# A change to a kernel

A Trainium2 kernel in raw Bass. Each change is traced through the code before it is run; then its result is given, and at the end why.

## The inputs

From the reference program:

~~~python
kernel_name = 'mk_adaln_ffn_d1_seqx_r4_c4f3bc'
~~~

The reference program's inputs, by name, type and shape:

~~~text
x: float32 [8, 256, 512]
cond_2048: float32 [8, 512]
L0_cond_W_ih: float32 [512, 1536]
L0_cond_W_hh: float32 [512, 1536]
L0_cond_b_ih: float32 [1536]
L0_cond_b_hh: float32 [1536]
L0_ffn_w_gate: float32 [512, 8]
L0_ffn_w_gate_up: float32 [8, 512, 512]
L0_ffn_w_down: float32 [8, 256, 512]
L0_ffn_w_sh_gate_up: float32 [512, 2048]
L0_ffn_w_sh_down: float32 [1024, 512]
~~~

## The kernel

This version passes the check below. Parts that the changes do not touch are left out, as marked.

~~~python
from contextlib import ExitStack
import numpy as np
import concourse.bass as bass
from concourse import mybir
ALU = mybir.AluOpType
ACT = mybir.ActivationFunctionType
AX = mybir.AxisListType
F32 = mybir.dt.float32
F16 = mybir.dt.float16
U32 = mybir.dt.uint32
U8 = mybir.dt.uint8
P = 128
B, T, D = 8, 256, 512
KC = 4
E = 8
TB = 32
NBLK = T // TB
N = TB * B
SUB = 16
CH = 2048
NCHUNK = 24
# ... lines 22 to 32 stand in the diff
        self.q = {k: [] for k in ("pe", "dve", "act", "sp")}
        self.count = {}
        self.sems = {}
    def sem(self, name):
        self.sems[name] = self.ctx.enter_context(self.nc.semaphore(name))
        self.count[name] = 0
        return name
    def op(self, eng, fn, waits=(), post=None, by=1):
        if post is not None:
            self.count[post] += by
        self.q[eng].append((tuple(w for w in waits if w is not None), fn, post, by))
        return (post, self.count[post]) if post is not None else None
    def play(self, eng, e):
        met = {}
        for waits, fn, post, by in self.q[eng]:
            need = {}
            for s, v in waits:
                need[s] = max(need.get(s, 0), v)
# ... lines 51 to 54 left out
            ins = fn(e)
            if post is not None:
                ins.then_inc(self.sems[post], by)
def adaln_ffn(nc, x, h0, wih, whh, bih, bhh, wr, wgu, wd, ident, iota, y):
    with ExitStack() as ctx:
        f = Flow(nc, ctx)
        def psum(name):
            return ctx.enter_context(nc.psum_tensor(name, [P, 512], F32))
        arena = ctx.enter_context(nc.sbuf_tensor("arena", [P, 212800], U8))
        gi_d = nc.dram_tensor("gi_scratch", [NBLK, P, 12, N], F32)
        def view(off, n, dt):
            size = 2 if dt == F16 else 4
            return arena[:, off:off + n * size].bitcast(dt)
        psG = psum("psG")
        psM = psum("psM")
        psU = [psum("psU0"), psum("psU1")]
        psD = [psum(f"psD{i}") for i in range(4)]
# ... lines 72 to 79 stand in the diff
            return view(slot * CH, n * 512, F32)
        def half(slot, part):
            return view(slot * CH + part * 1024, 512, F16)
        hb = [view(U0 + 4096 * k, 2048, F16).rearrange("p (s c n) -> p s c n", s=2, c=KC) for k in range(2)]
        gi = [view(U0 + 8192 + 6144 * k, 1536, F32).rearrange("p (f n) -> p f n", f=12) for k in range(2)]
        xy = view(U0 + 20480, 1024, F32).rearrange("p (c n) -> p c n", c=KC)
        X = [view(o, 256, F32) for o in (U0 + 24576, U0 + 25600, 86 * CH)]
        AH = [view(o, 512, F16).rearrange("p (s n) -> p s n", s=2) for o in (U0 + 26624, U0 + 27648, 86 * CH + 1024)]
        g0 = U0 + 28672
        Tt = view(g0, 384, F32).rearrange("p (f m) -> p f m", f=12)
        g0 += 1536
        Hs, zh, mm, qq, ww, nn, zc, nc1 = [view(g0 + 128 * k, 32, F32) for k in range(8)]
        g0 += 1024
        c0 = U0 + 31232
        idf = view(c0, 128, F32)
        idh = view(c0 + 512, 128, F16)
        sc = view(c0 + 768, 32, F32)
        iot = view(c0 + 896, 8, F32)
        bi = view(c0 + 928, 12, F32)
        bh = view(c0 + 976, 12, F32)
        bs = view(c0 + 1024, 12, F32)
        bhn = view(c0 + 1072, 32, F32)
        wr_raw = view(c0 + 1200, 32, F32)
        wr_h = view(c0 + 1328, 64, F16).rearrange("p (s n) -> p s n", s=2)
        h0f = view(c0 + 1456, 32, F32)
        hst = [view(c0 + 1584 + 128 * k, 64, F16).rearrange("p (c s n) -> p c s n", s=2, c=KC) for k in range(2)]
        mx = view(c0 + 1840, 64, F32)
        gcol = view(c0 + 2096, 16, F32)
        rt = view(c0 + 2160, 128, F32)
        cmb = view(c0 + 2672, 32, F16).rearrange("p (t s e) -> p t s e", t=2, s=2)
# ... lines 110 to 120 stand in the diff
        def pv(fn, *waits):
            return f.op("dve", fn, waits, "prep_v")
        def pa(fn, *waits):
            return f.op("act", fn, waits, "prep_a")
        def col(k):
            return sc[:, k:k + 1]
# ... lines 127 to 143 stand in the diff
            return pa(lambda e: e.activation(in_, in_, ACT.Abs, accum_out=out), *waits)
        def spread(k0, nk, *dep):
            v = f.op("pe", lambda e: e.matmul(psM[0:nk, 0:128], gcol[:, k0:k0 + nk], idf[:, :], start=True, stop=True),
                     (*dep, v_a), "prep_p")
            v = pv(lambda e: e.tensor_reduce(mx[0:nk, 40:41], psM[0:nk, 0:128], AX.X, ALU.max), v)
            v = f.op("pe", lambda e: e.matmul(psM[:, 0:nk], mx[0:nk, 40:41].broadcast_to([nk, 128]), idf[0:nk, 0:nk],
                                              start=True, stop=True), (v,), "prep_p")
            return pv(lambda e: e.tensor_scalar(sc[:, k0:k0 + nk], psM[:, 0:nk], 2.0 ** -40, None, ALU.max), v)
        def floors(k0, nk, v):
            bits = sc[:, k0:k0 + nk].bitcast(U32)
            v = pv(lambda e: e.tensor_scalar(bits, bits, 0x7F800000, None, ALU.bitwise_and), v)
            v = pv(lambda e: e.reciprocal(sc[:, 8 + k0:8 + k0 + nk], sc[:, k0:k0 + nk]), v)
            return pv(lambda e: e.tensor_scalar(sc[:, 8 + k0:8 + k0 + nk], sc[:, 8 + k0:8 + k0 + nk],
                                                2.0 ** 14, None, ALU.mult), v)
        def prod(out, a, b, k, v):
# ... lines 159 to 176 stand in the diff
            v = pa(lambda e: e.activation(hi, src, ACT.Copy, scale=scale), dep, *free)
            return pv(lambda e: e.scalar_tensor_tensor(out=lo, in0=src, scalar=scale, in1=hi,
                                                       op0=ALU.mult, op1=ALU.subtract), v)
        def split_row(base, n, scale, dep, v):
            old = [v] * SHIFT
# ... lines 182 to 229 stand in the diff
                yield None
            for fc in range(12):
                n = 12 * p + fc
                ps = gi_ps[n % 6][:, 0:N]
                while n >= 6 and n - 6 not in v_ev:
                    yield None
                for c in range(KC):
                    for i, (px, pw) in enumerate(PROD):
                        w_ap = half(W_IH + c * 3 + fc // 4, pw)[:, (fc % 4) * 128:(fc % 4) * 128 + 128]
                        x_ap = half(XP[p % 2] + c // 2, px)[:, (c % 2) * 256:(c % 2) * 256 + 256]
                        st, sp_ = (c == 0 and i == 0), (c == KC - 1 and i == 2)
                        r = f.op("pe", lambda e, ps=ps, w_ap=w_ap, x_ap=x_ap, st=st, sp_=sp_:
                                 e.matmul(ps, w_ap, x_ap, start=st, stop=sp_),
# ... lines 243 to 264 stand in the diff
        def load_gi(s, free):
            off = (s * SUB * B) % N
            p = (s * SUB * B) // N
# ... lines 268 to 317 stand in the diff
        whv = [[view((W_HH + c * 3) * CH, 3 * 1024, F16)
# ... lines 319 to 324 stand in the diff
        def step_pe(t):
            prev = hst[(t + 1) % 2]
            first = True
            for c in range(KC):
                for part in range(2):
                    for j in range(4):
                        w_ap = whv[c][part][:, :, :, 32 * j:32 * j + 32]
                        l_ap = prev[:, c].rearrange("p s n -> p (s n)")
                        o_ap = psG[32 * j:32 * j + 16, 0:384]
                        fin = c == KC - 1 and part == 1 and j == 3
                        r = f.op("pe", lambda e, o_ap=o_ap, l_ap=l_ap, w_ap=w_ap, c=c, part=part, j=j:
                                 e.matmul(o_ap, l_ap, w_ap, start=(c == 0 and part == 0), stop=(c == KC - 1 and part == 1),
                                          tile_position=(0, 32 * j)),
                                 (state["lo"], v_hhs, v_psg) if first else (), "gru_p" if fin else None)
# ... lines 339 to 357 stand in the diff
                     s_z)
            w_ = gv(lambda e: e.scalar_tensor_tensor(out=c3(ww), in0=c3(qq), scalar=0.5, in1=gt[:, 4:8, :],
                                                     op0=ALU.mult, op1=ALU.add), q_)
            s_n = ga(lambda e: e.activation(nn, ww, ACT.Tanh, scale=col(C_TN)), w_)
            zh_ = gv(lambda e: e.scalar_tensor_tensor(out=zh, in0=Uz, scalar=1.0, in1=Hs, op0=ALU.add, op1=ALU.mult),
                     state["H"])
            m_ = gv(lambda e: e.tensor_tensor(mm, zc, nn, ALU.mult), s_n, zc_)
            while act_now:
                act_now.pop(0)()
            h_ = gv(lambda e: e.scalar_tensor_tensor(out=Hs, in0=zh, scalar=0.5, in1=mm, op0=ALU.mult, op1=ALU.add), m_)
            hi_ = gv(lambda e: e.scalar_tensor_tensor(out=new[:, :, 0], in0=c3(zh), scalar=0.5, in1=c3(mm),
                                                      op0=ALU.mult, op1=ALU.add))
            lo_ = gv(lambda e: e.tensor_tensor(new[:, :, 1], c3(Hs), new[:, :, 0], ALU.subtract), hi_)
            state["H"], state["lo"] = h_, lo_
            dst = hb[b % 2][:, :, :, tl * B:tl * B + B].rearrange("p s c n -> p c s n")
            state["kept"] = ga(lambda e: e.activation(dst, new, ACT.Copy), lo_, v_hb_free.get(b - 2))
            if (t + 1) % SUB == 0 and s + 2 < T // SUB:
                load_gi(s + 2, w_)
        v_u_free = [None, None]
        v_x_free = [None] * 3
        v_ah_free = [None] * 3
        v_cb_free = [None]
        v_cmb_free = [None]
        v_d_free = [None] * 4
        turn = [0]
        finished = [-1]
        def fv(fn, *w):
            return f.op("dve", fn, w, "ffn_v")
# ... lines 386 to 396 stand in the diff
                        v_lg = mm_(psM[:, tc * 8:tc * 8 + 8], hh[:, ph, c, tc * 128:tc * 128 + 128],
                                   wr_h[:, pw, c * 8:c * 8 + 8], st, sp_,
# ... lines 399 to 429 stand in the diff
                for k, o in enumerate(TC):
                    vp = fv(lambda e, k=k, o=o: e.tensor_scalar(pr[:, o], pr[:, o], sm[:, 8 + k:9 + k], CB,
                                                                ALU.mult, ALU.mult), v)
                for k, o in enumerate(TC):
                    v = fv(lambda e, k=k, o=o: e.scalar_tensor_tensor(
# ... lines 435 to 452 stand in the diff
                            route[e_] = r
                            v_cmb_free[0] = r
                        yield 60.0
            def unit_gu(n_, i):
                k = turn[0] % 2
                if i < 16:
                    cols = ((4 + i // 2, (i % 2) * 128), (4 + i // 2, 256 + (i % 2) * 128))
                else:
                    s = i - 16
                    cols = ((2 * (s // 4), (s % 4) * 128), (2 * (s // 4) + 1, (s % 4) * 128))
                for gu, (e_, o) in enumerate(cols):
                    while e_ not in v_gs:
                        yield None
                    for c in range(KC):
# ... lines 467 to 481 stand in the diff
                                  ("prep_a", f.count["prep_a"]))
                def up():
                    if "a" not in got:
                        gate()
                        act_now.remove(gate)
                    v = fv(lambda e: e.scalar_tensor_tensor(out=t_, in0=t_, scalar=1.0, in1=g,
                                                            op0=ALU.add, op1=ALU.mult), got["a"])
                    if late_dve:
                        late_dve.pop(0)()
                    al = A_RT if i < 16 else A_SH
                    v = fv(lambda e: e.scalar_tensor_tensor(out=t_, in0=t_, scalar=al, in1=u,
# ... lines 493 to 499 stand in the diff
                def low():
                    v = fv(lambda e: e.tensor_tensor(a_[:, 1], t_, a_[:, 0], ALU.subtract), got["hi"])
                    v_x_free[x_] = v
                    done[n_] = (v, x_)
                act_now.append(gate)
                ew.append(up)
            def unit_down(n_, i):
                while n_ not in done or (n_, i) and (i - 16) % 24 not in v_ds:
                    yield None
                v, k = done[n_]
                d_ = (i - 16) % 24
                for hc in range(4):
# ... lines 512 to 530 stand in the diff
            for n_, i in enumerate(order):
                r = yield from unit_gu(n_, i)
                if n_ == 23:
                    v_hb_free[b] = r
                if i >= 16:
                    elementwise(n_, i, r)
                if n_ > 1:
                    yield from unit_down(n_ - 2, order[n_ - 2])
                if i < 16:
                    if i % 2 == 0:
                        while "v" not in route or (n_ - 1 not in done and not late_ok(n_ - 1)):
                            yield None
                        yield from unit_cb(i)
                    elementwise(n_, i, r)
            yield from unit_down(22, order[22])
            yield from unit_down(23, order[23])
            while finished[0] != b:
                yield None
        def late_ok(n_):
            return not ew
        def do_work(budget):
            if ew:
                ew.pop(0)()
                budget -= 1700
# ... lines 555 to 564 stand in the diff
        def fill(budget):
            while budget > 0:
                if current[0] is None:
                    if not blocks:
                        return
                    current[0] = blocks.pop(0)
                    begun.add(len(begun) - NBLK + 1)
                c = next(current[0], "end")
                if c == "end":
                    current[0] = None
                    continue
                if c is None:
                    return
                budget -= c
        v_gi_read = []
        for _ in input_gates(0):
            while act_now:
                act_now.pop(0)()
        while act_now:
# ... lines 584 to 611 stand in the diff
            do_work(2500.0)
        block = ctx.enter_context(nc.Block())
# ... lines 614 to 620 stand in the diff
            f.play("pe", e)
        @block.vector
        def _(e):
            f.play("dve", e)
        @block.scalar
        def _(e):
            f.play("act", e)
def kernel(x, cond_2048, L0_cond_W_ih, L0_cond_W_hh, L0_cond_b_ih, L0_cond_b_hh, L0_ffn_w_gate,
# ... lines 629 to 635 left out
    arrays = {
        "x": c(np.asarray(x).transpose(2, 1, 0).reshape(4, 128, 8, 256).transpose(1, 2, 0, 3).reshape(128, 8192)),
        "h0": c(rows(np.asarray(cond_2048).T).reshape(128, 32)),
        "wih": c(rows(L0_cond_W_ih).reshape(128, 4, 3, 512)[:, :, [0, 2, 1]].reshape(128, 6144)),
# ... lines 640 to 657 left out
    got = r.results[0]["y"]
    return c(got.reshape(128, 8, 4, 32, 8).transpose(4, 1, 3, 2, 0).reshape(8, 256, 512))
~~~

## The check

Each version is built for the chip and then run in the instruction-level simulator with its race detector on. The run must end, and the outputs must be finite and agree with the reference within bounds. A version can fail by a data race, a semaphore race, a deadlock, NaN or inf, wrong values, a read of memory that it has not written, or a refusal by the build. The simulator fills memory that was never written with NaN and refuses most reads of bytes that still belong to an earlier tile.

## Change 1, to the kernel above

~~~diff
--- before.py
+++ after.py
@@ -22,11 +22,14 @@
 A_SH = 2.0 ** -64
 A_RT = 2.0 ** -74
 CB = 1024.0
-QUOTA = 3000.0
+QUOTA = 4300.0
+WINDOW_0 = 3000.0
 WINDOW = 2000.0
-PRE_MAX = 12
-QUOTA_F = 3050.0
+PRE_MAX = 8
+QUOTA_F = 3150.0
 CATCH_UP = 3600.0
+NEV = 4
+BLOCKS = [(32 * k, 32) for k in range(7)] + [(224, 16), (240, 16)]
 class Flow:
     def __init__(self, nc, ctx):
         self.nc, self.ctx = nc, ctx
@@ -72,8 +75,8 @@
         SHIFT = 2
         W_HH, W_GU, W_D = 0, 12, 60
         W_IH = 60 + SHIFT
-        XP = [W_IH + 12 + SHIFT + 3 * k for k in range(2)]
-        EV = XP[1] + 3
+        XP = [W_IH + 12 + SHIFT + 4 * k for k in range(2)]
+        EV = XP[1] + 4
         XALL = W_GU + SHIFT + 32
         U0 = 87 * CH
         def raw(slot, n):
@@ -110,11 +113,11 @@
         idx = view(c0 + 2736, 16, U32)
         Uv = view(c0 + 2800, 96, F32)
         assert c0 + 3184 <= 212800 and g0 <= c0
-        for n_ in ("ld_a", "ld_x", "ld_ih", "ld_hh", "ld_gu0", "ld_gu1", "ld_gu2", "ld_gu3", "ld_d", "ld_gi0",
+        for n_ in ("ld_a", "ld_x0", "ld_x1", "ld_x2", "ld_x3", "ld_ih0", "ld_ih1", "ld_hh0", "ld_hh1", "ld_gu0", "ld_gu1", "ld_gu2", "ld_gu3", "ld_d0", "ld_d1", "ld_d2", "ld_d3", "ld_gi0",
                    "ld_gi1", "ld_xy", "ld_xp0", "ld_xp1", "st_y", "prep_v", "prep_a", "prep_p", "gi_p", "gi_a",
                    "gru_p", "gru_v", "gru_a", "ffn_p", "ffn_v", "ffn_a"):
             f.sem(n_)
-        for k in range(8):
+        for k in range(NEV):
             f.sem(f"st_gi{k}")
         def ld(out, in_, post, *waits):
             return f.op("sp", lambda e: e.dma_start(out, in_), waits, post, 16)
@@ -127,17 +130,19 @@
         (PX, PIH, PHH, PR, PH, PGU, PD) = range(7)
         SX, SIH, SHH, SR, SH_, SGU, SD = range(8, 15)
         (C_SH, C_TR, C_TN, C_GI, C_NC1, C_IR, C_MIR, C_TG, C_OUT, C_T0, C_T1) = range(16, 27)
-        v_ih = [ld(raw(W_IH + SHIFT + 6 * q, 6), wih[:, 3072 * q:3072 * (q + 1)], "ld_ih") for q in range(2)][-1]
-        v_x = ld(raw(XALL, 16), x, "ld_x")
-        v_hh = ld(raw(W_HH + SHIFT, 12), whh, "ld_hh")
-        for out, src in ((idf, ident), (iot, iota), (bi, bih), (bh, bhh), (wr_raw, wr), (h0f, h0)):
-            v_a = ld(out, src, "ld_a")
+        def piece(w, dst, n, k, sem, *waits):
+            return ld(raw(dst + n * k, n), w[:, 512 * n * k:512 * n * (k + 1)], sem, *waits)
+        v_ihl = [piece(wih, W_IH + SHIFT, 6, q, f"ld_ih{q}") for q in range(2)]
+        for out, src in ((idf, ident), (h0f, h0), (wr_raw, wr), (iot, iota), (bi, bih), (bh, bhh)):
+            v_a = f.op("act", lambda e, out=out, src=src: e.dma_start(out, src), (), "ld_a", 16)
+        v_xl = [piece(x, XALL, 4, q, f"ld_x{q}") for q in range(4)]
         v_xp, v_xs, v_gi_piece, v_st = {}, {}, {}, {}
         def load_xp(p):
-            v_xp[p] = ld(raw(XP[p % 2] + 1, 2), x[:, 1024 * p:1024 * (p + 1)], f"ld_xp{p % 2}", v_gi_piece.get(p - 2))
+            v_xp[p] = ld(raw(XP[p % 2] + SHIFT, 2), x[:, 1024 * p:1024 * (p + 1)], f"ld_xp{p % 2}", v_gi_piece.get(p - 2))
         load_xp(0)
+        v_hhl = [piece(whh, W_HH + SHIFT, 6, q, f"ld_hh{q}") for q in range(2)]
         load_xp(1)
-        v_gu = [ld(raw(W_GU + SHIFT + 12 * q, 12), wgu[:, 6144 * q:6144 * (q + 1)], f"ld_gu{q}") for q in range(2)]
+        v_gu = [piece(wgu, W_GU + SHIFT, 12, q, f"ld_gu{q}") for q in range(2)]
         def rowmax(out, in_, *waits):
             return pv(lambda e: e.tensor_reduce(out, in_, AX.X, ALU.max, apply_absolute_value=True), *waits)
         def rowsum(out, in_, *waits):
@@ -159,18 +164,17 @@
             return pv(lambda e: e.scalar_tensor_tensor(out=col(out), in0=col(a), scalar=k, in1=col(b),
                                                        op0=ALU.mult, op1=ALU.mult), v)
         for k in range(4):
-            v_xsum = rowsum(mx[:, k:k + 1], raw(XALL + 4 * k, 4), v_x)
-        v_gu += [ld(raw(W_GU + SHIFT + 12 * q, 12), wgu[:, 6144 * q:6144 * (q + 1)], f"ld_gu{q}", v_xsum)
-                 for q in range(2, 4)]
+            v_xsum = rowsum(mx[:, k:k + 1], raw(XALL + 4 * k, 4), v_xl[k])
+        v_gu += [piece(wgu, W_GU + SHIFT, 12, q, f"ld_gu{q}", v_xsum) for q in range(2, 4)]
         v_psg = pv(lambda e: e.memset(psG[:, :], 0.0))
-        rowmax(gcol[:, PIH:PIH + 1], raw(W_IH + SHIFT, 12), v_ih)
-        rowmax(gcol[:, PHH:PHH + 1], raw(W_HH + SHIFT, 12), v_hh)
         rowmax(gcol[:, PR:PR + 1], wr_raw, v_a)
         rowmax(gcol[:, PH:PH + 1], h0f, v_a)
+        for q in range(2):
+            v = rowmax(mx[:, 8 + q:9 + q], raw(W_IH + SHIFT + 6 * q, 6), v_ihl[q])
+        v = rowmax(gcol[:, PIH:PIH + 1], mx[:, 8:10], v)
         v = rowmax(gcol[:, PX:PX + 1], mx[:, 0:4], v_xsum)
-        v = spread(0, 5, v)
-        v = pv(lambda e: e.tensor_scalar(col(PH), col(PH), 1.0, None, ALU.max), v)
-        v_sc = v = floors(0, 5, v)
+        v = spread(0, 2, v)
+        v_sc = floors(0, 2, v)
         def split(dst, shift, scale, dep, *free):
             src = raw(dst + shift, 1)
             hi, lo = half(dst, 0), half(dst, 1)
@@ -182,48 +186,70 @@
             for k in range(n):
                 old.append(split(base + k, SHIFT, scale, dep, old[-SHIFT]))
             return old[-1]
-        def split_xp(p):
-            v = v_sc
-            for k in range(2):
-                v = split(XP[p % 2] + k, 1, col(SX), v_xp[p], v, v_gi_piece.get(p - 2))
-            v_xs[p] = v
-        split_xp(0)
-        v_ihs = split_row(W_IH, 12, col(SIH), v_ih, v_sc)
-        v = prod(C_SH, SHH, SH_, 1.0, v_sc)
-        v = prod(C_TN, PHH, PH, 2.0 ** -28, v)
-        v = pv(lambda e: e.tensor_scalar(col(C_TR), col(C_TN), 0.5, None, ALU.mult), v)
-        v = prod(C_T0, PX, PIH, 2.0 ** -28, v)
-        v = prod(C_GI, C_T0, C_SH, 1.0, v)
-        v = prod(C_IR, PR, PH, 2.0 ** -28, v)
-        v = prod(C_MIR, PR, PH, -(2.0 ** -28), v)
-        v = pv(lambda e: e.tensor_tensor(bs[:, 0:12], bi[:, 0:12], bh[:, 0:12], ALU.add), v)
+        for k in range(2):
+            v_xs[0] = split(XP[0] + k, SHIFT, col(SX), v_xp[0], v_sc)
+        v_ihs = split_row(W_IH, 12, col(SIH), v_ihl[1], v_sc)
+        for q in range(2):
+            v = rowmax(mx[:, 10 + q:11 + q], raw(W_HH + SHIFT + 6 * q, 6), v_hhl[q])
+        v = rowmax(gcol[:, PHH:PHH + 1], mx[:, 10:12], v)
+        v = spread(2, 3, v)
+        v = pv(lambda e: e.tensor_scalar(col(PH), col(PH), 1.0, None, ALU.max), v)
+        v_s2 = v = floors(2, 3, v)
+        v_cs = prod(C_SH, SHH, SH_, 1.0, v)
+        v_tn = prod(C_TN, PHH, PH, 2.0 ** -28, v)
+        v_t0 = prod(C_T0, PX, PIH, 2.0 ** -28, v)
+        prod(C_IR, PR, PH, 2.0 ** -28, v)
+        prod(C_MIR, PR, PH, -(2.0 ** -28), v)
+        v = pv(lambda e: e.tensor_tensor(bs[:, 0:12], bi[:, 0:12], bh[:, 0:12], ALU.add), v_a)
+        prod(C_GI, C_T0, C_SH, 1.0, v_t0)
+        pv(lambda e: e.tensor_scalar(col(C_TR), col(C_TN), 0.5, None, ALU.mult), v_tn)
         v = pv(lambda e: e.tensor_copy(bs[:, 4:8], bi[:, 4:8]), v)
-        v = pv(lambda e: e.tensor_scalar(bs, bs, col(C_SH), None, ALU.mult), v)
-        v_bias = v
-        split_xp(1)
-        v_hhs = split_row(W_HH, 12, col(SHH), v_hh, v_sc)
-        v = pv(lambda e: e.tensor_scalar(bh, bh, col(C_SH), None, ALU.mult), v_bias)
+        v = pv(lambda e: e.tensor_scalar(bh, bh, col(C_SH), None, ALU.mult), v)
+        v_bias = pv(lambda e: e.tensor_scalar(bs, bs, col(C_SH), None, ALU.mult), v)
+        v_hhs = split_row(W_HH, 12, col(SHH), v_hhl[1], v_s2)
         c3 = lambda a: a.rearrange("p (c b) -> p c b", b=B)
-        for b in range(B):
-            v = pv(lambda e, b=b: e.tensor_copy(c3(bhn)[:, :, b], bh[:, 4:8]), v)
-        v = pv(lambda e: e.tensor_copy(idh, idf), v_a)
         h03 = c3(h0f)
-        v = pv(lambda e: e.tensor_scalar(hst[1][:, :, 0], h03, col(SH_), None, ALU.mult), v)
-        v = pv(lambda e: e.scalar_tensor_tensor(out=hst[1][:, :, 1], in0=h03, scalar=col(SH_), in1=hst[1][:, :, 0],
-                                                op0=ALU.mult, op1=ALU.subtract), v)
-        v = pv(lambda e: e.tensor_scalar(Hs, h0f, col(SH_), None, ALU.mult), v)
-        v = pv(lambda e: e.memset(nc1, -0.5), v)
-        v = pv(lambda e: e.tensor_scalar(nc1, nc1, col(SH_), None, ALU.mult), v)
-        v = pv(lambda e: e.tensor_scalar(wr_h[:, 0], wr_raw, col(SR), None, ALU.mult), v)
+        pv(lambda e: e.tensor_copy(c3(bhn), bh[:, 4:8].rearrange("p (c o) -> p c o", o=1).broadcast_to([P, KC, B])), v_bias)
+        v = pv(lambda e: e.tensor_scalar(hst[1][:, :, 0], h03, col(SH_), None, ALU.mult), v_s2)
+        vn = pv(lambda e: e.memset(nc1, -0.5))
+        pv(lambda e: e.tensor_scalar(Hs, h0f, col(SH_), None, ALU.mult))
+        pv(lambda e: e.scalar_tensor_tensor(out=hst[1][:, :, 1], in0=h03, scalar=col(SH_), in1=hst[1][:, :, 0],
+                                            op0=ALU.mult, op1=ALU.subtract), v)
+        pv(lambda e: e.tensor_scalar(nc1, nc1, col(SH_), None, ALU.mult), vn)
+        v = pv(lambda e: e.tensor_scalar(wr_h[:, 0], wr_raw, col(SR), None, ALU.mult), v_s2)
+        pv(lambda e: e.tensor_copy(idh, idf), v_a)
         v_small = pv(lambda e: e.scalar_tensor_tensor(out=wr_h[:, 1], in0=wr_raw, scalar=col(SR), in1=wr_h[:, 0],
                                                       op0=ALU.mult, op1=ALU.subtract), v)
+        class Splits:
+            def __init__(self, base, n, scale, dep, start, done):
+                self.base, self.n, self.scale, self.dep, self.done = base, n, scale, dep, done
+                self.low = [start] * SHIFT
+                self.high = []
+            def ahead(self):
+                k = len(self.high)
+                if k < self.n and k < len(self.low):
+                    src, hi = raw(self.base + SHIFT + k, 1), half(self.base + k, 0)
+                    self.high.append(pa(lambda e: e.activation(hi, src, ACT.Copy, scale=self.scale),
+                                        self.dep(k), self.low[k]))
+                    return True
+            def follow(self):
+                k = len(self.low) - SHIFT
+                src = raw(self.base + SHIFT + k, 1)
+                hi, lo = half(self.base + k, 0), half(self.base + k, 1)
+                self.low.append(pv(lambda e: e.scalar_tensor_tensor(out=lo, in0=src, scalar=self.scale, in1=hi,
+                                                                    op0=ALU.mult, op1=ALU.subtract), self.high[k]))
+                self.done(k, self.low[-1])
+            def ready(self):
+                return len(self.low) - SHIFT < len(self.high)
+            def over(self):
+                return len(self.low) - SHIFT == self.n
         PROD = ((0, 0), (0, 1), (1, 0))
         act_now = []
         late_dve = []
         ew = []
         work = []
         gi_ps = [psU[0], psU[1], *psD]
-        ev = [view(EV * CH + 1024 * k, 256, F32) for k in range(8)]
+        ev = [view(EV * CH + 1024 * k, 256, F32) for k in range(NEV)]
         v_ev, v_evs = {}, {}
         def input_gates(p):
             while p not in v_xs:
@@ -243,22 +269,24 @@
                                  (v_ihs, v_xs[p], v_ev.get(n - 6)) if st else (), "gi_p" if sp_ else None)
                         yield 109.0
                 def evacuate(n=n, fc=fc, ps=ps, r=r):
-                    v_ev[n] = f.op("act", lambda e: e.activation(ev[n % 8], ps, ACT.Identity, bias=bs[:, fc:fc + 1],
+                    v_ev[n] = f.op("act", lambda e: e.activation(ev[n % NEV], ps, ACT.Identity, bias=bs[:, fc:fc + 1],
                                                                  scale=col(C_GI)),
-                                   (r, v_bias, v_evs.get(n - 8)), "gi_a")
-                    v_evs[n] = ld(gi_d[p, :, fc, :], ev[n % 8], f"st_gi{n % 8}", v_ev[n])
+                                   (r, v_bias, v_evs.get(n - NEV)), "gi_a")
+                    v_evs[n] = ld(gi_d[p, :, fc, :], ev[n % NEV], f"st_gi{n % NEV}", v_ev[n])
                     v_st.setdefault(p, []).append(v_evs[n])
                 act_now.append(evacuate)
             v_gi_piece[p] = r
             if p + 2 < NBLK:
                 load_xp(p + 2)
-                work.insert(0, (1500, lambda: split_xp(p + 2)))
+                split_x(p + 2)
             if p == NBLK - 1:
                 while len(v_st.get(p, ())) < 12:
                     yield None
                 stored = [w for q in v_st.values() for w in q]
+                while not v_gus:
+                    yield None
                 for q in range(4):
-                    v_d.append(ld(raw(W_D + SHIFT + 6 * q, 6), wd[:, 3072 * q:3072 * (q + 1)], "ld_d", r, *v_gus, *stored))
+                    v_d.append(piece(wd, W_D + SHIFT, 6, q, f"ld_d{q}", r, *v_gus, *stored))
                 load_xy(0)
         v_d, v_gus, v_gs, v_ds = [], [], {}, {}
         v_gil, v_xyl, v_xys = {}, {}, {}
@@ -268,50 +296,59 @@
             assert len(v_st[p]) == 12
             v_gil[s] = ld(gi[s % 2], gi_d[p, :, :, off:off + SUB * B], f"ld_gi{s % 2}", *v_st[p], free)
         def load_xy(b):
-            v_xyl[b] = ld(xy, x[:, 1024 * b:1024 * (b + 1)].rearrange("p (c n) -> p c n", c=KC), "ld_xy", v_xys.get(b - 1))
+            v_xyl[b] = ld(xy[:, :, 0:BLOCKS[b][1] * B], of_tokens(x, b), "ld_xy", v_xys.get(b - 1))
+        def of_tokens(a, b):
+            t0, nt = BLOCKS[b]
+            q, o = t0 // TB, (t0 % TB) * B
+            return a[:, 1024 * q:1024 * (q + 1)].rearrange("p (c n) -> p c n", c=KC)[:, :, o:o + nt * B]
         def max_gu(k):
             v_mgu.append(rowmax(mx[:, k:k + 1], raw(W_GU + SHIFT + 2 * k, 2), v_gu[k // 6]))
         v_mgu = []
+        splits = []
+        def split_x(p):
+            def done(k, v):
+                if k == 1:
+                    v_xs[p] = v
+            splits.insert(0, Splits(XP[p % 2], 2, col(SX), lambda k: v_xp[p], v_gi_piece.get(p - 2), done))
+        def stages(k0, last, then):
+            got = {}
+            def s1():
+                v = rowmax(gcol[:, k0:k0 + 1], mx[:, 0:24], last())
+                got["p"] = f.op("pe", lambda e: e.matmul(psM[0:1, 0:128], gcol[:, k0:k0 + 1], idf[:, :],
+                                                         start=True, stop=True), (v, v_a), "prep_p")
+            def s2():
+                v = pv(lambda e: e.tensor_reduce(mx[0:1, 40:41], psM[0:1, 0:128], AX.X, ALU.max), got["p"])
+                got["p"] = f.op("pe", lambda e: e.matmul(psM[:, 0:1], mx[0:1, 40:41].broadcast_to([1, 128]), idf[0:1, 0:1],
+                                                         start=True, stop=True), (v,), "prep_p")
+            def s3():
+                v = pv(lambda e: e.tensor_scalar(sc[:, k0:k0 + 1], psM[:, 0:1], 2.0 ** -40, None, ALU.max), got["p"])
+                then(floors(k0, 1, v))
+            work.extend([(300, s1), (300, s2), (1200, s3)])
         def prep_gu():
             for k in range(PRE_MAX, 24):
                 work.append((1150, lambda k=k: max_gu(k)))
-            state_ = {}
-            def scale():
-                v = rowmax(gcol[:, PGU:PGU + 1], mx[:, 0:24], v_mgu[-1])
-                v = spread(PGU, 1, v)
-                v = floors(PGU, 1, v)
-                state_["old"] = [prod(C_TG, PGU, PH, 2.0 ** -29, v)] * SHIFT
-            work.append((2500, scale))
+            def done(k, v):
+                if k % 4 == 3:
+                    v_gs[k // 4] = v
+                if k == 47:
+                    v_gus.append(v)
+            def then(v):
+                v = prod(C_TG, PGU, PH, 2.0 ** -29, v)
+                splits.append(Splits(W_GU, 48, col(SGU), lambda k: v_gu[k // 12], v, done))
+            stages(PGU, lambda: v_mgu[-1], then)
+        def prep_down():
+            bound = [None]
             def one(k):
-                old = state_["old"]
-                old.append(split(W_GU + k, SHIFT, col(SGU), v_gu[k // 12], old[-SHIFT]))
-                if k % 4 == 3:
-                    v_gs[k // 4] = old[-1]
-                if k == 47:
-                    v_gus.append(old[-1])
-            for k in range(48):
-                work.append((640, lambda k=k: one(k)))
-        def prep_down():
-            state_ = {}
-            def bound(k):
-                state_["b"] = pa(lambda e: e.activation(raw(W_D, 1), raw(W_D + SHIFT + k, 1), ACT.Abs,
-                                                        accum_out=mx[:, k:k + 1]), v_d[-1], state_.get("b"))
+                bound[0] = pa(lambda e: e.activation(raw(W_D, 1), raw(W_D + SHIFT + k, 1), ACT.Abs,
+                                                     accum_out=mx[:, k:k + 1]), v_d[k // 6], bound[0])
             for k in range(24):
-                work.append((600, lambda k=k: bound(k)))
-            def scale():
-                v = rowmax(gcol[:, PD:PD + 1], mx[:, 0:24], state_["b"])
-                v = spread(PD, 1, v)
-                v = floors(PD, 1, v)
+                work.append((500, lambda k=k: one(k)))
+            def then(v):
                 v = prod(C_T0, PGU, PH, 2.0 ** 3, v)
                 v = prod(C_T1, C_T0, C_T0, 1.0, v)
-                state_["old"] = [prod(C_OUT, PD, C_T1, 2.0 ** -13, v)] * SHIFT
-            work.append((2500, scale))
-            def one(k):
-                old = state_["old"]
-                old.append(split(W_D + k, SHIFT, col(SD), v_d[-1], old[-SHIFT]))
-                v_ds[k] = old[-1]
-            for k in range(24):
-                work.append((640, lambda k=k: one(k)))
+                v = prod(C_OUT, PD, C_T1, 2.0 ** -13, v)
+                splits.append(Splits(W_D, 24, col(SD), lambda k: v_d[k // 6], v, v_ds.__setitem__))
+            stages(PD, lambda: bound[0], then)
         gv = lambda fn, *w: f.op("dve", fn, w, "gru_v")
         ga = lambda fn, *w: f.op("act", fn, w, "gru_a")
         state = {"lo": v_small, "H": v_small, "zh": None}
@@ -319,6 +356,7 @@
                 .rearrange("p (g s c k) -> p g s c k", g=3, s=2, c=KC)[:, :, part] for part in range(2)]
                for c in range(KC)]
         v_hb_free = {}
+        block_of = [b for b, (t0, n) in enumerate(BLOCKS) for _ in range(n)]
         Tf = Tt.rearrange("p f m -> p (f m)")
         U3 = c3(Uv)
         Ur, Un, Uz = Uv[:, 0:32], Uv[:, 32:64], Uv[:, 64:96]
@@ -339,19 +377,21 @@
                         first = False
             return r
         def step(t, v_mm):
-            b, tl = t // TB, t % TB
+            b = block_of[t]
+            tl = t - BLOCKS[b][0]
             s = t // SUB
             gt = gi[s % 2][:, :, (t % SUB) * B:(t % SUB) * B + B]
             new = hst[t % 2]
             t_r = gv(lambda e: e.transpose(Tf[:, 0:128], psG[:, 0:128]), v_mm)
-            t_nz = gv(lambda e: e.transpose(Tf[:, 128:384], psG[:, 128:384]))
+            t_n = gv(lambda e: e.transpose(Tf[:, 128:256], psG[:, 128:256]))
             u_r = gv(lambda e: e.tensor_tensor(U3[:, 0:4], Tt[:, 0:4, 0:B], Tt[:, 0:4, B:2 * B], ALU.add), t_r)
-            u_nz = gv(lambda e: e.tensor_tensor(U3[:, 4:12], Tt[:, 4:12, 0:B], Tt[:, 4:12, B:2 * B], ALU.add), t_nz)
+            t_z = gv(lambda e: e.transpose(Tf[:, 256:384], psG[:, 256:384]))
             g_r = gv(lambda e: e.tensor_tensor(U3[:, 0:4], U3[:, 0:4], gt[:, 0:4, :], ALU.add), u_r, v_gil[s])
             s_r = ga(lambda e: e.activation(Ur, Ur, ACT.Tanh, scale=col(C_TR)), g_r)
+            u_nz = gv(lambda e: e.tensor_tensor(U3[:, 4:12], Tt[:, 4:12, 0:B], Tt[:, 4:12, B:2 * B], ALU.add), t_z)
+            b_n = gv(lambda e: e.tensor_tensor(Un, Un, bhn, ALU.add), u_nz)
             g_z = gv(lambda e: e.tensor_tensor(U3[:, 8:12], U3[:, 8:12], gt[:, 8:12, :], ALU.add), u_nz)
             s_z = ga(lambda e: e.activation(Uz, Uz, ACT.Tanh, scale=col(C_TR)), g_z)
-            b_n = gv(lambda e: e.tensor_tensor(Un, Un, bhn, ALU.add), u_nz)
             q_ = gv(lambda e: e.scalar_tensor_tensor(out=qq, in0=Ur, scalar=1.0, in1=Un, op0=ALU.add, op1=ALU.mult),
                     s_r, b_n)
             zc_ = gv(lambda e: e.scalar_tensor_tensor(out=zc, in0=Uz, scalar=-1.0, in1=nc1, op0=ALU.add, op1=ALU.mult),
@@ -386,11 +426,13 @@
         def fa(fn, *w):
             return f.op("act", fn, w, "ffn_a")
         def ffn(b, v_h):
+            t0, nt = BLOCKS[b][0], BLOCKS[b][1] * B
+            ntc = nt // 128
             hh = hb[b % 2]
             def mm_(out, l_ap, r_ap, st, sp_, waits, post):
                 return f.op("pe", lambda e: e.matmul(out, l_ap, r_ap, start=st, stop=sp_), waits,
                             "ffn_p" if post else None)
-            for tc in range(2):
+            for tc in range(ntc):
                 for c in range(KC):
                     for i, (ph, pw) in enumerate(PROD):
                         st, sp_ = (c == 0 and i == 0), (c == KC - 1 and i == 2)
@@ -399,31 +441,32 @@
                                    (v_h, v_cb_free[0], v_small, ("prep_v", f.count["prep_v"])) if st else (), sp_)
                         yield 40.0
             route = {}
-            lg = psM[:, 0:16]
-            m8, pr, p8, t1, t2 = (rt[:, 16 * k:16 * k + 16] for k in range(5))
-            fi, w2, sm = rt[:, 80:96], rt[:, 96:112], rt[:, 112:128]
-            pair = lambda a: a.rearrange("p (t e) -> p t e", t=2)
-            TC = (slice(0, 8), slice(8, 16))
+            lg = psM[:, 0:8 * ntc]
+            m8, pr, p8, t1, t2 = (rt[:, 16 * k:16 * k + 8 * ntc] for k in range(5))
+            fi, w2, sm = rt[:, 80:80 + 8 * ntc], rt[:, 96:96 + 8 * ntc], rt[:, 112:128]
+            pair = lambda a: a.rearrange("p (t e) -> p t e", e=E)
+            ix = idx[:, 0:8 * ntc]
+            TC = (slice(0, 8), slice(8, 16))[:ntc]
             def router_1():
                 for o in TC:
                     v = fv(lambda e, o=o: e.max(m8[:, o], lg[:, o]), v_lg)
-                v = fv(lambda e: e.tensor_scalar(sm[:, 0:2], pair(m8)[:, :, 0], col(C_MIR), None, ALU.mult), v)
+                v = fv(lambda e: e.tensor_scalar(sm[:, 0:ntc], pair(m8)[:, :, 0], col(C_MIR), None, ALU.mult), v)
                 for k, o in enumerate(TC):
                     a = fa(lambda e, k=k, o=o: e.activation(pr[:, o], lg[:, o], ACT.Exp, bias=sm[:, k:k + 1],
                                                             scale=col(C_IR), accum_out=sm[:, 2 + k:3 + k]), v)
                 route["a"] = a
             def router_2():
-                v = fv(lambda e: e.reciprocal(sm[:, 4:6], sm[:, 2:4]), route["a"])
+                v = fv(lambda e: e.reciprocal(sm[:, 4:4 + ntc], sm[:, 2:2 + ntc]), route["a"])
                 for k, o in enumerate(TC):
                     v = fv(lambda e, k=k, o=o: e.tensor_scalar(pr[:, o], pr[:, o], sm[:, 4 + k:5 + k], None, ALU.mult), v)
                 for o in TC:
                     vm = fv(lambda e, o=o: e.max(p8[:, o], pr[:, o]), v)
                 for o in TC:
-                    vi = fv(lambda e, o=o: e.max_index(idx[:, o], p8[:, o], pr[:, o]), vm)
-                route["s"] = fv(lambda e: e.tensor_tensor(sm[:, 6:8], pair(p8)[:, :, 0], pair(p8)[:, :, 1], ALU.add), vm)
-                route["i"] = fv(lambda e: e.tensor_copy(fi, idx), vi)
+                    vi = fv(lambda e, o=o: e.max_index(ix[:, o], p8[:, o], pr[:, o]), vm)
+                route["s"] = fv(lambda e: e.tensor_tensor(sm[:, 6:6 + ntc], pair(p8)[:, :, 0], pair(p8)[:, :, 1], ALU.add), vm)
+                route["i"] = fv(lambda e: e.tensor_copy(fi, ix), vi)
             def router_3():
-                v = fv(lambda e: e.reciprocal(sm[:, 8:10], sm[:, 6:8]), route["s"])
+                v = fv(lambda e: e.reciprocal(sm[:, 8:8 + ntc], sm[:, 6:6 + ntc]), route["s"])
                 for k, o in enumerate(TC):
                     vt = fv(lambda e, k=k, o=o: e.tensor_scalar(t1[:, o], iot, fi[:, 8 * k:8 * k + 1], None, ALU.is_equal),
                             route["i"])
@@ -435,18 +478,18 @@
                         out=t2[:, o], in0=iot, scalar=fi[:, 8 * k + 1:8 * k + 2], in1=t1[:, o],
                         op0=ALU.is_equal, op1=ALU.add), vt, vp)
                 v = fv(lambda e: e.tensor_tensor(w2, pr, t2, ALU.mult), v)
-                v = fv(lambda e: e.tensor_copy(cmb[:, :, 0], pair(w2)), v, v_cmb_free[0])
-                route["v"] = fv(lambda e: e.tensor_tensor(cmb[:, :, 1], pair(w2), cmb[:, :, 0], ALU.subtract), v)
+                v = fv(lambda e: e.tensor_copy(cmb[:, 0:ntc, 0], pair(w2)), v, v_cmb_free[0])
+                route["v"] = fv(lambda e: e.tensor_tensor(cmb[:, 0:ntc, 1], pair(w2), cmb[:, 0:ntc, 0], ALU.subtract), v)
             for r_ in (router_1, router_2, router_3):
                 work.append((1000, r_))
             order = list(range(16, 24)) + list(range(16))
             done = {}
             def unit_cb(i):
                 e_ = i // 2
-                for tc in range(2):
+                for tc in range(ntc):
                     for s in range(2):
                         l_ap = cmb[:, tc, s, e_:e_ + 1].broadcast_to([P, 128])
-                        last = tc == 1 and s == 1
+                        last = tc == ntc - 1 and s == 1
                         r = mm_(psM[:, 128 * tc:128 * tc + 128], l_ap, idh, s == 0, s == 1,
                                 (route["v"], v_cb_free[0]), last)
                         if last:
@@ -467,15 +510,15 @@
                         for j, (ph, pw) in enumerate(PROD):
                             st, sp_ = (c == 0 and j == 0), (c == KC - 1 and j == 2)
                             w_ap = half(W_GU + e_ * 4 + c, pw)[:, o:o + 128]
-                            r = mm_(psU[k][:, 256 * gu:256 * gu + 256], w_ap, hh[:, ph, c, :], st, sp_,
+                            r = mm_(psU[k][:, 256 * gu:256 * gu + nt], w_ap, hh[:, ph, c, 0:nt], st, sp_,
                                     (v_h, v_u_free[k], v_gs[e_], *v_gi_read) if st else (), sp_ and gu == 1)
-                            yield 109.0
+                            yield nt / 2.4 + 2.5
                 return r
             def elementwise(n_, i, r):
                 k, x_ = turn[0] % 2, turn[0] % 3
                 turn[0] += 1
-                t_, a_ = X[x_], AH[x_]
-                g, u = psU[k][:, 0:256], psU[k][:, 256:512]
+                t_, a_ = X[x_][:, 0:nt], AH[x_][:, :, 0:nt]
+                g, u = psU[k][:, 0:nt], psU[k][:, 256:256 + nt]
                 got = {}
                 def gate():
                     got["a"] = fa(lambda e: e.activation(t_, g, ACT.Tanh, scale=col(C_TG)), r, v_x_free[x_],
@@ -493,7 +536,7 @@
                                                             op0=ALU.mult, op1=ALU.mult), v)
                     v_u_free[k] = v
                     if i < 16:
-                        v = fv(lambda e: e.tensor_tensor(t_, t_, psM[:, 0:256], ALU.mult), v, route[i // 2])
+                        v = fv(lambda e: e.tensor_tensor(t_, t_, psM[:, 0:nt], ALU.mult), v, route[i // 2])
                         v_cb_free[0] = v
                     got["hi"] = fa(lambda e: e.activation(a_[:, 0], t_, ACT.Copy), v, v_ah_free[x_])
                     late_dve.append(low)
@@ -512,19 +555,19 @@
                     for j, (pa_, pw) in enumerate(PROD):
                         st, sp_ = (n_ == 0 and j == 0), (n_ == 23 and j == 2)
                         w_ap = half(W_D + d_, pw)[:, hc * 128:hc * 128 + 128]
-                        r = mm_(psD[hc][:, 0:256], w_ap, AH[k][:, pa_, :], st, sp_,
+                        r = mm_(psD[hc][:, 0:nt], w_ap, AH[k][:, pa_, 0:nt], st, sp_,
                                 (v, v_ds[d_], v_d_free[hc]) if j == 0 else (), hc == 3 and j == 2)
-                        yield 109.0
+                        yield nt / 2.4 + 2.5
                 v_ah_free[k] = r
                 if n_ == 23:
                     def finish():
                         for hc in range(4):
                             v = fv(lambda e, hc=hc: e.scalar_tensor_tensor(
-                                out=xy[:, hc, :], in0=psD[hc][:, 0:256], scalar=col(C_OUT), in1=xy[:, hc, :],
+                                out=xy[:, hc, 0:nt], in0=psD[hc][:, 0:nt], scalar=col(C_OUT), in1=xy[:, hc, 0:nt],
                                 op0=ALU.mult, op1=ALU.add), r, v_xyl[b])
                             v_d_free[hc] = v
-                        v_xys[b] = ld(y[:, 1024 * b:1024 * (b + 1)].rearrange("p (c n) -> p c n", c=KC), xy, "st_y", v)
-                        if b + 1 < NBLK:
+                        v_xys[b] = ld(of_tokens(y, b), xy[:, :, 0:nt], "st_y", v)
+                        if b + 1 < len(BLOCKS):
                             load_xy(b + 1)
                         finished[0] = b
                     work.append((1400, finish))
@@ -555,10 +598,20 @@
             elif late_dve:
                 late_dve.pop(0)()
                 budget -= 500
+            for q in splits:
+                while q.ready() and budget > 0:
+                    q.follow()
+                    budget -= 680
+            splits[:] = [q for q in splits if not q.over()]
             while work and budget > 0:
                 c, fn = work.pop(0)
                 fn()
                 budget -= c
+                if fn.__name__ in ("s1", "s2"):
+                    break
+            for q in splits:
+                while q.ahead():
+                    pass
         begun = set()
         blocks = []
         current = [None]
@@ -584,28 +637,31 @@
             act_now.pop(0)()
         load_gi(0, None)
         load_gi(1, None)
+        split_x(1)
         for k in range(PRE_MAX):
             max_gu(k)
         prep_gu()
+        do_work(0.0)
         blocks += [input_gates(p) for p in range(1, NBLK)]
         downs = False
         for t in range(T):
-            while t % TB == 0 and t >= 2 * TB and t // TB - 2 not in v_hb_free:
+            b = block_of[t]
+            while t == BLOCKS[b][0] and b >= 2 and b - 2 not in v_hb_free:
                 fill(2700.0)
                 while act_now:
                     act_now.pop(0)()
                 do_work(2500.0)
             v_mm = step_pe(t)
-            fill(QUOTA if t < TB else (CATCH_UP if t // TB >= 1 and t // TB - 1 not in begun else QUOTA_F))
+            fill(QUOTA if t < TB else (CATCH_UP if b - 1 not in begun else QUOTA_F))
             step(t, v_mm)
             if not downs and v_d:
                 downs = True
                 v_gi_read.append(v_ev[12 * NBLK - 1])
                 prep_down()
-            do_work(WINDOW)
-            if (t + 1) % TB == 0:
-                blocks.append(ffn(t // TB, state["kept"]))
-        while blocks or current[0] is not None or work or ew or late_dve:
+            do_work(WINDOW_0 if t < TB else WINDOW)
+            if t + 1 == BLOCKS[b][0] + BLOCKS[b][1]:
+                blocks.append(ffn(b, state["kept"]))
+        while blocks or current[0] is not None or work or ew or late_dve or splits:
             fill(2700.0)
             while act_now:
                 act_now.pop(0)()
@@ -614,7 +670,7 @@
         @block.sync
         def _(e):
             f.play("sp", e)
-            for s in ("st_y", *(f"st_gi{k}" for k in range(8))):
+            for s in ("st_y", *(f"st_gi{k}" for k in range(NEV))):
                 e.wait_ge(f.sems[s], f.count[s])
         @block.tensor
         def _(e):
~~~

### Trace

1. Inventory of the diff, in order.
 - Constants: quotas, `PRE_MAX = 8`, `NEV = 4`, and nine `BLOCKS`, the last two of 16 steps.
 - Layout: `XP` stride 4, `EV` moved.
 - Semaphores: `ld_x0..3`, `ld_ih0/1`, `ld_hh0/1`, `ld_d0..3`, `st_gi0..3`. The small loads go to the act queue on `ld_a`.
 - Loads go through `piece`. The row maxima and scales are split into `spread(0,2)` and `spread(2,3)`.
 - The small preparation ops are reordered, and `bhn` is made with one broadcast.
 - `Splits`, `split_x` and three-part `stages` on psM replace the one-shot work items.
 - `input_gates(7)` waits for `v_gus`. `load_xy` and `finish` use `of_tokens`.
 - `step`: three transposes of psG and reordered gate ops.
 - `ffn`: widths `nt` and `ntc`. `do_work` and the main loop follow.

2. Layout. `W_IH = 62`, with raw data at 64..75. `XP = [76, 80]`: halves in 76,77 and 80,81, raw in 78,79 and 82,83. `EV = 84`, and four 1024-byte buffers fill slots 84,85. Slot 86 holds `X[2]` and `AH[2]`. W_D raw covers 62..85. Nothing among these overlaps except W_D, which its waits must cover (step 10).

3. Loads. `piece(x, XALL, 4, q)` covers 46..61 and columns 0..8191. gu0/gu1 cover 14..37. gu2/gu3 cover 38..61 and wait for `v_xsum`, the last read of XALL. hh raw is 2..13. The six `ld_a` loads share one semaphore, but every reader uses the last value, 96, which is the full total. The Trainium skill's page on DMA warns of two in-flight DMAs filling one partial count; no partial count is awaited here. `split_row(W_IH, ..., v_ihl[1], v_sc)` names only piece 1, but `v_sc` follows the rowmax that waited for piece 0. `v_s2` does the same for hh.

4. Scales. `spread(0,2)` reads gcol columns PX and PIH, both written. `spread(2,3)` reads PHH, PR and PH, all written. Its PE write to psM waits on a DVE value later than the previous psM read. `prod(C_GI, C_T0, C_SH, 1.0, v_t0)`: C_SH precedes `v_t0` on DVE. `bh` is scaled after `bs` has read it, because `v` comes from the copy after that sum. `v_bias` is later than C_GI, so the ACT evacuation sees both. `Hs` carries no wait, but the op before it on this queue waited for `v_s2`. `v_small` ends this group. The broadcast gives [P, 4, 8] against `c3(bhn)`, the same shape.

5. `Splits`. `low` starts with two entries, so `high[k]` waits for `low[k]`, the low part of row k-2, whose raw slot is the destination. The low op waits for `high[k]`. For XP the start value is `v_gi_piece.get(p - 2)`, so old halves have been read. `split_x(2)` runs inside `input_gates(0)`, then `split_x(1)` is inserted in front. S(1) has start None, but slots 80,81 have no earlier user. Could ACT block forever on `v_xp[2]`? Every wait tuple comes from an op already emitted, so emission order is a topological order and no cycle exists.

6. Do the build loops end, and does `assert len(v_st[p]) == 12` hold? At t=0, `do_work(3000)` follows S(1) and S(2), four times 680, so `v_xs[1]` exists. From t=1 a fill of 4300 emits 40 of 144 matmuls. Piece 1 ends at t=4 and piece 7 near t=26. `load_gi(2)` is at t=15 and needs piece 1; `load_gi(4)` is at t=47 and needs piece 2. Both hold. The evacuation ring waits on `v_evs.get(n - NEV)`, the store of the same buffer.

7. psM is now shared over three `do_work` calls. Could s1 overwrite router logits or combine weights? The GU stage: 16 `max_gu` items go 1 at t=0, 3 each at t=1..4, 2 at t=5 and 1 at t=6, where s1 also runs. s2 is at t=7 and s3 at t=8. No ffn is active then.

8. Each `do_work` can follow only two GU rows, because `ahead` runs only two past `low`. 48 rows take 24 calls, so `v_gus` is set in the call at t=32. ffn(0) was appended at t=31. The fill at t=33 (3600) finishes `input_gates(7)`, emits ffn(0)'s logits (24 yields of 40) and appends the routers. Only then does `prep_down()` append its items, so `router_1` precedes s1. Had `v_gus` come by t=30, s1 would stand before `router_1`; the count gives 32.

9. During the down stages ffn(0) stands at n_=2: `unit_down(0, 16)` needs `v_ds[0]`, made only after s3. `unit_cb` comes at n_=8, so no combine data lies in psM. s1's PE write waits for a DVE rowmax issued after `router_2`, which waited for the Exp reads of psM. `unit_cb`'s writes follow PE waits on `v_ds`, later than s3's read.

10. The W_D load waits for `r`, `v_gus` and all stores. Slot 60, the scratch of `one`, was GU raw, last read before `v_gus`. Rows use `v_d[k // 6]`, matching six slots per piece. `mx[:, 0:24]` is filled by all 24 items before s1.

11. psU reuse: at t=33 ffn(0)'s first `unit_gu` is emitted with `v_gi_read` still empty. Is the last read of psU[0], evacuation n=90, ordered? The matmul waits for `v_h`, the ACT copy of t=31. Evacuation 90 was emitted near t=26 on the same ACT queue. The Trainium skill's PSUM page gives ScalarE's queue as strict FIFO, so the attached increment of the later op covers it. psD is first written after `v_ds`.

12. `step`. `t_n` writes Tf[:, 128:256] and `t_z` writes 256:384. `u_nz` waits for the later one. `b_n` and `g_z` wait for `u_nz` and touch different columns. All psG reads precede `lo`, which gates the next PE write. `w_`, the last gi read, frees the gi buffer.

13. Short blocks. For b=7, q=7 and o=0; for b=8, q=7 and o=128; nt=128 and ntc=1. `pair` with e=8 gives [P,1,8], matching `cmb[:, 0:1, 0]`. `sm` slices are one column wide, each written before its read. `hb[0]` for b=8 waits for `v_hb_free[6]`, and the loop at t=240 makes it exist. The two y stores cover both halves of columns 7168..8191. The final loop also tests `splits`.

14. Weighing. No fault was found. The riskiest new access is the staged psM write during prep_down; the `v_ds` condition in `unit_down` and the t=32 count close it. Next is psU reuse before `v_gi_read`, closed by `v_h`. The forecast is a pass, with remaining risk in the left-out lines and the schedule count.

Verdict before the run: it passes the check (chance of passing: 87 in 100).

### Result

The version failed with a data race.

~~~text
PsumBankConflict: PSUM bank conflict (core 0): Activation READ(psU0) and the earlier PE WRITE(psU0) both use PSUM bank 2, partitions 0-31, and nothing orders them: the earlier instruction is PE instruction #15472 and engine Activation is only synchronized with PE instructions through #15444.
Prior Instruction I-16537 :  PE Matmult out=[dt.float32@psU0_set:[[512, 128], [1, 128]]] in=[dt.float16@arena_set+91392:[[106400, 128], [1, 128]], dt.float16@arena_set+13568:[[106400, 128], [1, 128]]] start_tensor_calc=False stop_tensor_calc=False tile_size=(128, 128) tile_position=(0, 0) 
Current Instruction I-31624 : ACT Activation wait:S[ffn_p]>=408 out=[dt.float32@arena_set+50688:[[53200, 128], [1, 128]]] in=[dt.float32@psU0_set:[[512, 128], [1, 128]], 0, dt.float32@arena_set+52567:[[53200, 128], [1, 1]], 0] func=ActivationFunctionType.Tanh  update:S[ffn_a]++1
~~~

## Trying a fix

A Tanh `gate` reads psU0 while PE instruction #15472 writes it; Activation follows PE only through #15444. Seven blocks post 58 `ffn_p` counts each, 406. Block 7's single logit group makes 407 and its first `unit_gu` 408, so the reader is its gate 0. Unit 1 takes 24 matmuls on psU1; 28 after #15444 is unit 2's fourth matmul, on psU0 again. With `nt` 128 a unit costs about 1340: logits 480 plus two units make 3160, under `CATCH_UP` 3600. Thus one `fill` emits unit 2 before gate 0 and `up` 0, and its wait takes a stale `v_u_free[0]`. The short `BLOCKS` with the `nt` yield set this off. `unit_gu` must hold until `up` n_-2 is emitted; waiting there covers every budget.

~~~diff
--- before.py
+++ after.py
@@ -504,4 +504,6 @@
                     s = i - 16
                     cols = ((2 * (s // 4), (s % 4) * 128), (2 * (s // 4) + 1, (s % 4) * 128))
+                while len(ew) > 1:
+                    yield None
                 for gu, (e_, o) in enumerate(cols):
                     while e_ not in v_gs:
~~~

When unit n_ starts, `ew` can hold only `up` n_-2 and n_-1 in order, so a length of at most one means the former, with its gate, is emitted and `v_u_free[k]` is current. Each `do_work` pops one entry, so the loop ends. The X, AH and psM reuse already waits on `done` or on an empty `ew`. The remaining risk is a later fault in the two short blocks, which the race hid. Chance of passing: 88 in 100.

The patched version passed the check.

The run confirms that holding `unit_gu` until `len(ew) > 1` is false removes the conflict and that nothing behind it fails; the patched version was not run on a chip. The patch cures the fault: the wait now names the right reader. It gives up only emitting a third unit ahead of the first unit's `up`; all of change 1 stays. The same test could stand in the `enumerate(order)` loop before `unit_gu`.

## Why change 1 failed

A wait tuple can name only a reader already emitted, so the bank's next writer must be emitted after `up()` has set `v_u_free[k]`. Before the change only pace kept that order for unit 2 of a block, with no test: a full-width unit costs 2616, most of a fill. A chip run is exposed too: the Trainium skill's PSUM page says such overlap raises PSUM_COLLISION and corrupts reads, and an early overwrite loses the gate values (not run).

The trace in hindsight. Step 13 is where the trace missed it. It checked "nt=128 and ntc=1" for shapes only, and never asked what `yield nt / 2.4 + 2.5` does to the pace of emission. Step 11 asked only about the last gi evacuation before "ffn(0)'s first `unit_gu`"; `v_u_free[k]` in the same wait tuple was never followed from one unit to the next. Step 4 errs on a detail: the op just before `Hs` is the `nc1` memset, which waits for nothing; the `hst` op ahead of it waited for `v_s2`, so the order that it concludes still holds. Step 5's remark that every wait tuple comes from an op already emitted rules out cycles, but it also means that a reader not yet emitted cannot be waited for.

Printed code shows the gap: `elementwise` only appends `gate` and `up`, and `unit_down`, the consumer that needs `done`, first runs after `unit_gu` of n_=2. The weighing in step 14 named psU reuse but closed it with `v_h`, which covers the old gi evacuation and not reuse inside a block.

To carry over. When a change lets a generator emit further ahead under a time budget, through cheaper units or a larger budget, check for each reused bank that the reader's wait entry has been recorded before the next writer's wait tuple is formed, unless another wait orders the two. A stale entry still builds and orders against the wrong use.
